# A change to a kernel

A Trainium2 kernel in raw Bass. Each change is traced through the code before it is run; then its result is given, and at the end why.

## The inputs

From the reference program:

~~~python
kernel_name = 'mk_flamingo_gated_d4_seqx_r8_6b99dd'
~~~

The reference program's inputs, by name, type and shape:

~~~text
x: float32 [8, 256, 128]
ctx_1024: float32 [8, 512, 128]
itok_BxS_8_8191: int32 [8, 256]
itok_BxS2_1_8191: int32 [8, 512]
mask_BxSxS2_if1: int32 [8, 256, 512]
mask_SxS2_bk0: bool [256, 512]
mask_BxS2_bk1: bool [8, 512]
g_xattn: float32 [4]
g_ffn: float32 [4]
L0_xattn_Wq: float32 [128, 128]
L0_xattn_bq: float32 [128]
L0_xattn_Wk: float32 [128, 128]
L0_xattn_bk: float32 [128]
L0_xattn_Wv: float32 [128, 128]
L0_xattn_bv: float32 [128]
L0_xattn_Wo: float32 [128, 128]
L0_xattn_bo: float32 [128]
L0_ffn_Wg: float32 [128, 8]
L0_ffn_W1: float32 [8, 128, 512]
L0_ffn_b1: float32 [8, 512]
L0_ffn_W2: float32 [8, 512, 128]
L0_ffn_b2: float32 [8, 128]
L1_xattn_w_query: float32 [128, 16, 64]
L1_xattn_b_query: float32 [16, 1, 64]
L1_xattn_w_value: float32 [128, 16, 64]
L1_xattn_b_value: float32 [16, 1, 64]
L1_xattn_w_key: float32 [128, 16, 64]
L1_xattn_b_key: float32 [16, 1, 64]
L1_xattn_w_projection: float32 [16, 128, 64]
L1_xattn_b_projection: float32 [1, 128]
L1_ffn_rhs: float32 [128, 128]
L2_xattn_W_q: float32 [128, 128]
L2_xattn_W_k: float32 [128, 128]
L2_xattn_W_v: float32 [128, 128]
L2_xattn_W_o: float32 [128, 128]
L2_ffn_router_W: float32 [128, 15]
L2_ffn_router_b: float32 [15]
L2_ffn_sW1: float32 [128, 128]
L2_ffn_sb1: float32 [128]
L2_ffn_sW2: float32 [128, 128]
L2_ffn_sb2: float32 [128]
L2_ffn_eW1: float32 [15, 128, 128]
L2_ffn_eb1: float32 [15, 128]
L2_ffn_eW2: float32 [15, 128, 128]
L2_ffn_eb2: float32 [15, 128]
L3_xattn_Wq: float32 [128, 128]
L3_xattn_bq: float32 [128]
L3_xattn_Wk: float32 [128, 128]
L3_xattn_bk: float32 [128]
L3_xattn_Wv: float32 [128, 128]
L3_xattn_bv: float32 [128]
L3_xattn_Wo: float32 [128, 128]
L3_xattn_bo: float32 [128]
L3_ffn_weight: float32 [128, 128]
L3_ffn_bias: float32 [128]
~~~

## The kernel

This version passes the check below. Parts that the changes do not touch are left out, as marked.

~~~python
from contextlib import ExitStack
import numpy as np
import concourse.bass as bass
from concourse import mybir
P = 128
B, S, S2, D = 8, 256, 512, 128
NTILE = B * S // P
QT = S // P
KT = S2 // P
CHUNK = 512
NCHUNK = B * S // CHUNK
HEADS = 16
BIG = 2.0 ** 100
LN_EPS = 1e-5
# ... lines 15 to 22 left out
class Phase:
    used = []
    def __init__(self, nc, name):
        self.nc, self.name, self.stack = nc, name, ExitStack()
# ... lines 27 to 31 left out
    def sb(self, name, shape, dt=F32):
        return self.stack.enter_context(self.nc.sbuf_tensor(f"{self.name}_{name}", shape, dt))
    def ps(self, name, shape, dt=F32):
        return self.stack.enter_context(self.nc.psum_tensor(f"{self.name}_{name}", shape, dt))
    def sem(self, name):
        handle = self.nc.alloc_semaphore(f"{self.name}_{name}")
        Phase.used.append(handle)
        return handle
# ... lines 40 to 49 left out
def load_phase(nc, io, res):
    with Phase(nc, "load") as ph:
# ... lines 52 to 54 left out
        res.qkv_in, res.ctx_in = ph.sem("qkv_in"), [ph.sem(f"ctx_in{i}") for i in range(CTX_LOADS)]
        x_in = [ph.sem(f"x_in{c}") for c in range(NCHUNK)]
        stats_done, aggr_done = ph.sem("stats_done"), ph.sem("aggr_done")
# ... lines 58 to 103 left out
def tile_stats(dve, res, t, n, base, stats_done, aggr_done):
    for k in range(n):
        tile = bass.ds(t + k, 1)
        dve.bn_stats(res.stats[:, tile, :].rearrange("p o s -> p (o s)"), res.X[:, tile, :].rearrange("p o d -> p (o d)")).then_inc(stats_done, 1)
    dve.wait_ge(stats_done, base + n)
    for k in range(n):
        tile = bass.ds(t + k, 1)
        dve.bn_aggr(res.mv[:, tile, :].rearrange("p o s -> p (o s)"), res.stats[:, tile, :].rearrange("p o s -> p (o s)")).then_inc(aggr_done, 1)
def norm_phase(nc, io, res, name, transposed=True, router=None):
    with Phase(nc, name) as ph:
        std = ph.sb("std", [P, NTILE])
        r0 = ph.sb("r0", [P, NTILE])
        rr = ph.sb("rr", [P, NTILE])
        rstd = ph.sb("rstd", [P, NTILE])
        var_eps = ph.sb("var_eps", [P, NTILE])
        psT = [ph.ps(f"psT{i}", [P, CHUNK]) for i in range(2)]
        var_done, std_done, newton = ph.sem("var_done"), ph.sem("std_done"), ph.sem("newton")
        xn_done, xn_pool, turned, copied = ph.sem("xn_done"), ph.sem("xn_pool"), ph.sem("turned"), ph.sem("copied")
# ... lines 122 to 191 left out
def layer0_attention(nc, io, res):
    scale = 1.0 / float(np.sqrt(L0_E))
# ... lines 194 to 198 left out
def attend_layer0(nc, io, res, outer, O, scale):
    n_chunks = B * S2 // CHUNK
    ctxT = res.ctxT
    LEAD = 4
# ... lines 203 to 208 left out
    with Phase(nc, "a0a") as ph:
# ... lines 210 to 242 left out
        res.stores = [(s, 96) for s in k_stored] + [(s, 16) for s in wk_stored + wv_stored]
# ... lines 244 to 257 left out
        with ph.block() as block:
            @block.gpsimd
            def _(pool):
# ... lines 261 to 263 left out
                def subtract(t, b):
# ... lines 265 to 312 left out
            def _(pe):
# ... lines 314 to 337 left out
                def bias(out, at, n):
# ... lines 339 to 508 left out
def project_out(nc, io, res, ph, O, wo_name, bo_name, gate, constants):
# ... lines 510 to 512 left out
    psT = [ph.ps(f"psT{i}", [P, CHUNK]) for i in range(2)]
    psY = [ph.ps(f"psY{i}", [P, CHUNK]) for i in range(2)]
    w_in, turned, copied, projected, added = (ph.sem(n) for n in ("w_in", "turned", "copied", "projected", "added"))
    stats_done, aggr_done, zeroed = ph.sem("stats_done"), ph.sem("aggr_done"), ph.sem("zeroed")
# ... lines 517 to 565 left out
ROW_HALVES = L0_CAPACITY // P
class QueueConstants:
    def __init__(self, ph):
        self.wg, self.iota = ph.sb("wg", [P, L0_EXPERTS]), ph.sb("iota", [P, L0_EXPERTS])
        self.tri_f, self.tri = ph.sb("tri_f", [P, P]), ph.sb("tri", [P, P], BF16)
        self.lane, self.tile_no = ph.sb("lane", [P, 1]), ph.sb("tile_no", [P, NTILE])
        self.place_f, self.place = ph.sb("place_f", [P, L0_CAPACITY]), ph.sb("place", [P, L0_CAPACITY], BF16)
# ... lines 573 to 580 left out
class Router:
    def __init__(self, ph, io, res, E, top_k, w_name, b_name, constants=None):
        self.constants = constants
        self.io, self.res, self.E, self.top_k, self.w_name, self.b_name = io, res, E, top_k, w_name, b_name
        self.wide = [P, NTILE, E]
        if constants:
            self.wg, self.iota = constants.wg, constants.iota
        else:
            self.wg, self.bg, self.iota = ph.sb("wg", [P, E]), ph.sb("bg", [P, E]), ph.sb("iota", [P, E])
        self.prob = ph.sb("prob", [P, NTILE, E])
        self.top, self.den, self.rec = ph.sb("top", [P, NTILE]), ph.sb("den", [P, NTILE]), ph.sb("rec", [P, NTILE])
        self.val, self.idx, self.idxf = ph.sb("val", [P, NTILE, 8]), ph.sb("idx", [P, NTILE, 8], U32), ph.sb("idxf", [P, NTILE, 8])
        self.onehot = ph.sb("onehot", [P, top_k, NTILE, E])
        self.psL = ph.ps("psL", [P, NTILE, E])
        self.w_in, self.logits, self.biased, self.topped, self.shifted, self.exped, self.summed, self.inverted, self.normed = (
            ph.sem(n) for n in ("router_in", "logits", "biased", "topped", "shifted", "exped", "summed", "inverted", "normed"))
        self.sorted_, self.indexed, self.floated, self.hot = (ph.sem(n) for n in ("sorted", "indexed", "floated", "hot"))
# ... lines 598 to 604 left out
        io, E, w_name, b_name = self.io, self.E, self.w_name, self.b_name
# ... lines 606 to 611 left out
    def scalar(self, act):
        act.wait_ge(self.shifted, 1)
        act.activation(self.prob[:], self.prob[:], ACT.Exp).then_inc(self.exped, 1)
    def vector(self, dve):
        wide, b_name, top_k = self.wide, self.b_name, self.top_k
        if not self.constants:
            dve.wait_ge(self.w_in, 48 if b_name else 32)
        dve.wait_ge(self.logits, NCHUNK)
        if b_name:
            dve.tensor_tensor(self.prob[:], self.psL[:], self.bg[:].unsqueeze(1).to_broadcast(wide), ALU.add).then_inc(self.biased, 1)
        else:
            dve.tensor_copy(self.prob[:], self.psL[:]).then_inc(self.biased, 1)
        dve.wait_ge(self.biased, 1)
        dve.tensor_reduce(self.top[:], self.prob[:], AX.X, ALU.max).then_inc(self.topped, 1)
        dve.wait_ge(self.topped, 1)
        dve.tensor_tensor(self.prob[:], self.prob[:], self.top[:].unsqueeze(2).to_broadcast(wide), ALU.subtract).then_inc(self.shifted, 1)
        dve.wait_ge(self.exped, 1)
        dve.tensor_reduce(self.den[:], self.prob[:], AX.X, ALU.add).then_inc(self.summed, 1)
        dve.wait_ge(self.summed, 1)
        dve.reciprocal(self.rec[:], self.den[:]).then_inc(self.inverted, 1)
        dve.wait_ge(self.inverted, 1)
        dve.tensor_tensor(self.prob[:], self.prob[:], self.rec[:].unsqueeze(2).to_broadcast(wide), ALU.mult).then_inc(self.normed, 1)
        dve.wait_ge(self.normed, 1)
        for t in range(NTILE):
            dve.max(self.val[:, t, :], self.prob[:, t, :]).then_inc(self.sorted_, 1)
        for t in range(NTILE):
            dve.wait_ge(self.sorted_, t + 1)
            dve.max_index(self.idx[:, t, :], self.val[:, t, :], self.prob[:, t, :]).then_inc(self.indexed, 1)
        dve.wait_ge(self.indexed, NTILE)
        dve.tensor_copy(self.idxf[:], self.idx[:]).then_inc(self.floated, 1)
        dve.wait_ge(self.floated, 1)
        for k in range(top_k):
            dve.tensor_tensor(self.onehot[:, k], self.iota[:].unsqueeze(1).to_broadcast(wide),
                              self.idxf[:, :, k:k + 1].to_broadcast(wide), ALU.is_equal).then_inc(self.hot, 1)
        dve.wait_ge(self.hot, top_k)
def layer0_experts(nc, io, res):
    E = L0_EXPERTS
# ... lines 649 to 659 left out
def queue_up(nc, io, res, ph, router, xn_dram, y_dram, weight, token, target):
    E, capacity = L0_EXPERTS, L0_CAPACITY
# ... lines 662 to 669 left out
    psT = ph.ps("psT", [P, E])
# ... lines 671 to 679 left out
    empty, away = ph.sb("empty", [P, ROW_HALVES, E]), ph.sb("away", [P, ROW_HALVES, E])
# ... lines 681 to 684 left out
    with ph.block() as block:
        @block.sync
        def _(sp):
            sp.dma_start(xn_dram.rearrange("(t p) d -> p t d", p=P), res.xn[:]).then_inc(xn_out, 16)
# ... lines 689 to 694 left out
        def _(act):
            act.copy(queue.tri[:], queue.tri_f[:]).then_inc(ones_cast, 1)
            act.copy(queue.place[:], queue.place_f[:]).then_inc(iota_cast, 1)
            router.scalar(act)
            act.wait_ge(router.hot, 2)
            act.copy(chose[:], onehot[:]).then_inc(ones_cast, 1)
# ... lines 701 to 724 left out
        def _(pool):
            pool.memset(zeros[:], 0.0).then_inc(zero_made, 1)
            pool.tensor_scalar(tile_one[:], queue.tile_no[:], 1.0, None, ALU.add).then_inc(rows_named, 1)
            for e in range(E):
                for half in range(ROW_HALVES):
                    pool.tensor_scalar(row_no[:, half, e:e + 1], queue.lane[:], float(2 * N_TOKENS + e * capacity + half * P + 2 * P), None,
# ... lines 731 to 738 left out
        def _(dve):
# ... lines 740 to 744 left out
            dve.reciprocal(inv[:], pair[:]).then_inc(step, 1)
# ... lines 746 to 750 left out
            dve.tensor_scalar(first[:], psT[:], float(capacity), None, ALU.min).then_inc(step, 1)
            dve.wait_ge(step, 6)
            for k in range(2):
# ... lines 754 to 763 left out
                dve.tensor_reduce(place[:, k], count[:, k], AX.X, ALU.add).then_inc(step, 1)
                dve.wait_ge(step, done + 2)
                dve.tensor_scalar(kept[:, k], place[:, k], float(capacity), None, ALU.is_le).then_inc(step, 1)
                dve.tensor_scalar(slot[:, k], place[:, k], 1.0, None, ALU.subtract).then_inc(step, 1)
# ... lines 768 to 779 left out
            dve.tensor_scalar(tile_rows[:], tiles, 1.0, 0.0, ALU.subtract, ALU.max).then_inc(step, 1)
# ... lines 781 to 783 left out
            dve.scalar_tensor_tensor(away[:], lane_rows[:], 2.0, second, ALU.mult, ALU.add).then_inc(step, 1)
# ... lines 785 to 787 left out
            dve.scalar_tensor_tensor(away[:], tiles, float(2 * P), away[:], ALU.mult, ALU.add).then_inc(step, 1)
            dve.wait_ge(step, done + 9)
            dve.tensor_tensor(away[:], away[:], empty[:], ALU.add).then_inc(step, 1)
            dve.wait_ge(step, done + 10)
            dve.tensor_scalar(target[:], away[:], float(2 * P), None, ALU.subtract).then_inc(row_made, 1)
            dve.wait_ge(row_made, 2)
def queued_experts(nc, io, res, xn_dram, y_dram, weight, token, target):
    E, H = L0_EXPERTS, L0_HIDDEN
    HC = H // P
    C = L0_CAPACITY
    AHEAD = 4
    with Phase(nc, "f0e") as ph:
# ... lines 800 to 808 left out
        psT = [ph.ps(f"psT{i}", [P, C]) for i in range(2)]
        psH = [ph.ps(f"psH{i}", [P, C]) for i in range(4)]
        psY = [ph.ps(f"psY{i}", [P, ROW_HALVES, D]) for i in range(2)]
        w_in, x_in = [ph.sem(f"w_in{i}") for i in range(2)], [ph.sem(f"x_in{e}") for e in range(E)]
        turned, x_copied, hidden, acted = ph.sem("turned"), ph.sem("x_copied"), ph.sem("hidden"), ph.sem("acted")
        made, y_copied, scattered = ph.sem("made"), ph.sem("y_copied"), ph.sem("scattered")
        y_in = [ph.sem(f"y_in{c}") for c in range(NCHUNK)]
        weighted, added, zeroed, stats_done, aggr_done = ph.sem("weighted"), ph.sem("added"), ph.sem("zeroed"), ph.sem("stats_done"), ph.sem("aggr_done")
        with ph.block() as block:
            @block.sync
            def _(sp):
# ... lines 820 to 827 left out
                for e in range(2, E):
                    sp.wait_ge(made, e - 1)
                    load(e, e % 2)
                sp.wait_ge(scattered, 16 * ROW_HALVES * E)
                for c in range(NCHUNK):
                    rows = y_dram[2 * c * CHUNK:2 * (c + 1) * CHUNK]
# ... lines 834 to 851 left out
            def _(pe):
                def turn(e):
# ... lines 854 to 856 left out
                    for r in range(ROW_HALVES):
                        last = pe.transpose(psT[e % 2][:, r * P:(r + 1) * P], xg[:, e, r, :], res.ident[:])
                    last.then_inc(turned, 1)
                turn(0)
                for e in range(E):
# ... lines 862 to 866 left out
                    for k in range(HC):
                        if e > 0:
                            pe.wait_ge(acted, (e - 1) * HC + k + 1)
                        pe.matmul(psH[k][:], w1[b][:, k * P:(k + 1) * P], xgT[b][:], start=True, stop=True).then_inc(hidden, 1)
                    if e >= 2:
                        pe.wait_ge(y_copied, e - 1)
                    for r in range(ROW_HALVES):
                        pe.matmul(psY[b][:, r, :], res.ones[:], b2[b][:], start=True, stop=False)
                        for k in range(HC):
                            pe.wait_ge(acted, e * HC + k + 1)
                            last = pe.matmul(psY[b][:, r, :], hT[b][:, k, r * P:(r + 1) * P], w2[b][:, k, :], start=False, stop=(k == HC - 1))
                    last.then_inc(made, 1)
            @block.scalar
            def _(act):
                for e in range(E):
                    b = e % 2
                    act.wait_ge(w_in[b], 64 * (e // 2 + 1))
                    if e >= 2:
                        act.wait_ge(made, e - 1)
                    for k in range(HC):
                        act.wait_ge(hidden, e * HC + k + 1)
                        act.activation(hT[b][:, k, :], psH[k][:], ACT.Gelu_apprx_tanh, bias=b1[b][:, k:k + 1]).then_inc(acted, 1)
                for c in range(NCHUNK):
                    act.wait_ge(y_in[c], 16)
                    for t in range(4 * c, 4 * c + 4):
                        last = act.activation(yg[:, t, 1, :], yg[:, t, 1, :], ACT.Copy, scale=weight[:, 1, t:t + 1])
                    last.then_inc(weighted, 1)
            @block.vector
            def _(dve):
                def copy_x(e):
                    dve.wait_ge(turned, e + 1)
                    if e >= 2:
                        dve.wait_ge(hidden, (e - 1) * HC)
                    dve.tensor_copy(xgT[e % 2][:], psT[e % 2][:]).then_inc(x_copied, 1)
# ... lines 901 to 903 left out
                for e in range(E):
                    if e + 1 < E:
                        copy_x(e + 1)
                    dve.wait_ge(made, e + 1)
                    dve.tensor_copy(y[:, e], psY[e % 2][:]).then_inc(y_copied, 1)
                for c in range(NCHUNK):
                    dve.wait_ge(y_in[c], 16)
                    for t in range(4 * c, 4 * c + 4):
                        dve.scalar_tensor_tensor(res.X[:, t, :], yg[:, t, 0, :], weight[:, 0, t:t + 1], res.X[:, t, :],
                                                 ALU.mult, ALU.add).then_inc(added, 1)
                    dve.wait_ge(added, 5 * c + 4)
                    dve.wait_ge(weighted, c + 1)
                    x = res.X[:, 4 * c:4 * c + 4, :]
                    dve.tensor_tensor(x, x, yg[:, 4 * c:4 * c + 4, 1, :], ALU.add).then_inc(added, 1)
                    dve.wait_ge(added, 5 * c + 5)
                    tile_stats(dve, res, 4 * c, 4, 4 * c, stats_done, aggr_done)
                dve.wait_ge(aggr_done, NTILE)
class SharedRouter(Router):
    def __init__(self, ph, io, res, combine):
        super().__init__(ph, io, res, 15, 3, "L2_router_W", "L2_router_b")
        self.combine = combine
        self.mask = ph.sb("mask", [P, NTILE, 15])
        self.shared_done, self.step = ph.sem("shared_done"), ph.sem("route_step")
    def shared(self, dve):
        dve.tensor_copy(self.combine[:, 0, :], self.res.gates[:, 6:7].to_broadcast([P, NTILE])).then_inc(self.shared_done, 1)
        dve.wait_ge(self.shared_done, 1)
    def vector(self, dve):
        super().vector(dve)
        mask, onehot, step = self.mask, self.onehot, self.step
        dve.tensor_tensor(mask[:], onehot[:, 0], onehot[:, 1], ALU.add).then_inc(step, 1)
        dve.wait_ge(step, 1)
        dve.tensor_tensor(mask[:], mask[:], onehot[:, 2], ALU.add).then_inc(step, 1)
        dve.wait_ge(step, 2)
        dve.scalar_tensor_tensor(self.combine[:, 1:, :].rearrange("p e t -> p t e"), mask[:], self.res.gates[:, 6:7], self.prob[:],
# ... lines 938 to 943 stand in the diff
        E = L2_EXPERTS
        self.w1, self.w2 = ph.sb("w1", [P, E, D]), ph.sb("w2", [P, E, D])
        self.b1, self.b2 = ph.sb("b1", [P, E]), ph.sb("b2", [E, D])
        self.weights_in = [ph.sem(f"weights_in{g}") for g in range(L2_LOADS)]
    def sync(self, sp):
        super().sync(sp)
        io, n = self.io, L2_EXPERTS // L2_LOADS
        sp.dma_start(self.b1[:], io["L2_b1"]).then_inc(self.weights_in[0], 16)
        sp.dma_start(self.b2[:], io["L2_b2"]).then_inc(self.weights_in[0], 16)
        for g in range(L2_LOADS):
            some = slice(n * g, n * g + n)
            sp.dma_start(self.w1[:, some, :], io["L2_W1"][some].rearrange("e d h -> d e h")).then_inc(self.weights_in[g], 16)
# ... lines 956 to 962 stand in the diff
        norm_phase(nc, io, res, "n5", router=router)
        with Phase(nc, "f2e") as ph:
            ahead = MaskConstants(ph, res.narrow, io, res.keys[LayerThree.keys])
            w1, w2, b1, b2, weights_in = router.w1, router.w2, router.b1, router.b2, router.weights_in
            stats_done, aggr_done = ph.sem("stats_done"), ph.sem("aggr_done")
            hT = [ph.sb(f"hT{i}", [P, NTILE * P]) for i in range(LEAD + 1)]
            cT = ph.sb("cT", [E, NTILE, P])
# ... lines 970 to 975 stand in the diff
                @block.tensor
                def _(pe):
                    def hide(e, c):
                        n = e * NCHUNK + c
                        if n >= H_RING:
                            pe.wait_ge(acted, n - H_RING + 1)
# ... lines 982 to 990 stand in the diff
                            last = pe.matmul(psY[m % 2][:, t, :], hT[e % (LEAD + 1)][:, (4 * c + t) * P:(4 * c + t + 1) * P], w2[:, e, :],
                                             start=True, stop=True)
                        last.then_inc(made, 1)
                    def turn_combine(c):
                        pe.wait_ge(router.step, 3)
                        if c >= 1:
                            pe.wait_ge(c_copied, c)
                        for t in range(4):
                            last = pe.transpose(psB[0:E, t, :], combine[:, :, 4 * c + t], res.ident[:])
                        last.then_inc(c_turned, 1)
                    def output_bias(c):
                        pe.wait_ge(c_copied, NCHUNK)
                        if c >= 1:
                            pe.wait_ge(b2_added, c)
                        for t in range(4):
                            last = pe.matmul(psB[:, t, :], cT[:, 4 * c + t, :], b2[:], start=True, stop=True)
                        last.then_inc(b2_made, 1)
# ... lines 1008 to 1022 stand in the diff
                        if e == 0:
                            act.wait_ge(weights_in[0], 64)
                        for c in range(NCHUNK):
                            n = e * NCHUNK + c
                            if e > LEAD:
                                act.wait_ge(made, (e - LEAD - 1) * NCHUNK + c + 1)
                            act.wait_ge(hidden, n + 1)
                            act.activation(hT[e % (LEAD + 1)][:, c * CHUNK:(c + 1) * CHUNK], psH[n % H_RING][:], ACT.Relu, bias=b1[:, e:e + 1]).then_inc(acted, 1)
                            if e == B2_TURN + LEAD:
                                act.wait_ge(c_turned, c + 1)
                                act.copy(cT[:, 4 * c:4 * c + 4, :], psB[0:E]).then_inc(c_copied, 1)
# ... lines 1034 to 1065 stand in the diff
HEAD_ROWS = len(COMBOS) * HEAD_E
GROUP_ROWS = 64
RUNS = ((0, 3), (3, 5), (5, 6))
N_COPIES = 6
RING = 3
V_COLS = 32
SLOT = HEAD_E + 1
QUAD = 4
QUADS = HEADS // QUAD
HALF = HEADS // 2
class LayerTwo:
    name, weights, keys, q_bias = "a2", "L2", 0, False
    scale = 1.0 / float(np.sqrt(HEAD_E))
    gate, sink, slopes = 2, 1.0, True
class LayerThree:
    name, weights, keys, q_bias = "a3", "L3", 1, True
    scale = float(D) ** -0.5
# ... lines 1083 to 1085 left out
class NarrowBuffers:
    def __init__(self, nc, ph):
        self.k_op = [ph.sb(f"k_op{i}", [P, PAIRS, S2], BF16) for i in range(RING)]
        self.q_op = [ph.sb(f"q_op{i}", [P, PAIRS, S], BF16) for i in range(RING)]
        self.values = [ph.sb(f"values{i}", [P, KT, HEADS, V_COLS]) for i in range(RING)]
        self.wq, self.wv, self.wo = ([ph.sb(f"{n}{i}", [P, D]) for i in range(2)] for n in ("wq", "wv", "wo"))
        self.bq, self.bv, self.bo = ph.sb("bq", [P, 1]), ph.sb("bv", [P, 1]), ph.sb("bo", [1, D])
        self.pos_scr = nc.dram_tensor("pos_parts", [B, 3, S2], BF16).ap()
    def load_keys(self, sp, ks, u, r, sem):
        one = bass.ds(u, 1)
        for j in range(2):
            for first, end in RUNS:
                rows_j = slice(j * GROUP_ROWS + first * HEAD_E, j * GROUP_ROWS + end * HEAD_E)
# ... lines 1099 to 1107 left out
class NarrowConstants:
    def __init__(self, ph, nb, keys):
        self.nb = nb
        self.slopes, self.slopes_b = ph.sb("slopes", [9, HEADS, S]), ph.sb("slopes_b", [9, HEADS, S], BF16)
        self.pos = ph.sb("pos", [B, S2], I32)
        self.posf, self.posr = ph.sb("posf", [B, S2]), ph.sb("posr", [B, S2])
        self.pos_parts = ph.sb("pos_parts", [B, 3, S2], BF16)
        self.const_in, self.filled, self.ones_set = (ph.sem(n) for n in ("const_in", "filled", "ones_set"))
        self.slopes_cut, self.pos_cut, self.placed, self.weights_in = (ph.sem(n) for n in ("slopes_cut", "pos_cut", "placed", "weights_in"))
        self.keys, self.ones_made, nb.first_keys = keys, ph.sem("ones_made"), ph.sem("first_keys")
    def sync(self, sp, io):
# ... lines 1119 to 1121 left out
        for i, w in enumerate(("L2", "L3")):
# ... lines 1123 to 1139 left out
    def scalar(self, act):
        act.wait_ge(self.const_in, 32)
        act.copy(self.slopes_b[:], self.slopes[:]).then_inc(self.slopes_cut, 1)
        act.wait_ge(self.slopes_cut, 1)
    def vector(self, dve):
        p0, p1, p2 = (self.pos_parts[:, k, :] for k in range(3))
        cut = self.pos_cut
        dve.wait_ge(self.const_in, 32)
        dve.tensor_copy(self.posf[:], self.pos[:]).then_inc(cut, 1)
        dve.wait_ge(cut, 1)
        dve.tensor_copy(p0, self.posf[:]).then_inc(cut, 1)
        dve.wait_ge(cut, 2)
        dve.tensor_tensor(self.posr[:], self.posf[:], p0, ALU.subtract).then_inc(cut, 1)
        dve.wait_ge(cut, 3)
        dve.tensor_copy(p1, self.posr[:]).then_inc(cut, 1)
        dve.wait_ge(cut, 4)
        dve.tensor_tensor(p2, self.posr[:], p1, ALU.subtract).then_inc(cut, 1)
    def gpsimd(self, pool):
        nb = self.nb
        for r in range(RING):
            for t in range(PAIRS):
                last = pool.memset(nb.k_op[r][:, t, :], 1.0)
            last.then_inc(self.ones_made, 1)
        for r in range(RING):
            for k in range(KT):
                for h in range(0, HEADS, QUAD):
                    last = pool.memset(nb.values[r][:, k, h:h + QUAD, :], 0.0)
            last.then_inc(self.filled, 1)
        pool.wait_ge(self.filled, RING)
        pool.wait_ge(self.ones_made, RING)
        for r in range(RING):
            for s in range(2):
                heads = nb.values[r][:].rearrange("p k (g s j) m -> p (k g) s j m", g=2, s=2)[:, :, s, :, s * SLOT + HEAD_E]
                pool.memset(heads, 1.0).then_inc(self.ones_set, 1)
        pool.wait_ge(self.ones_set, 2 * RING)
class MaskConstants:
    def __init__(self, ph, nb, io, keys):
        self.nb, self.io = nb, io
        self.tri_i, self.triT_i = ph.sb("tri_i", [P, QT, S2], U8), ph.sb("triT_i", [P, KT, S], U8)
        self.padT_i, self.pad_i = ph.sb("padT_i", [P, B, KT], U8), ph.sb("pad_i", [P, B, S2], U8)
        self.mask_in, self.mask_done = ph.sem("mask_in"), ph.sem("mask_done")
        self.keys, nb.first_keys = keys, ph.sem("first_keys")
    def gpsimd(self, pool):
        nb, io = self.nb, self.io
        pool.dma_start(self.tri_i[:], io["tri"].rearrange("(t p) k -> p t k", p=P)).then_inc(self.mask_in, 16)
        pool.dma_start(self.triT_i[:], io["triT"].rearrange("(t p) q -> p t q", p=P)).then_inc(self.mask_in, 16)
        pool.dma_start(self.padT_i[:], io["padT"]).then_inc(self.mask_in, 16)
        pool.dma_start(self.pad_i[:].rearrange("p b k -> p (b k)"), io["pad"].partition_broadcast(P)).then_inc(self.mask_in, 16)
        for r in range(RING):
            pool.memset(nb.k_op[r][:], 1.0).then_inc(self.mask_done, 1)
        pool.wait_ge(self.mask_done, RING)
        nb.load_keys(pool, self.keys, 0, 0, nb.first_keys)
        pool.wait_ge(self.mask_in, 64)
        pool.tensor_scalar(nb.tri[:], self.tri_i[:], BIG, None, ALU.mult).then_inc(self.mask_done, 1)
        pool.tensor_scalar(nb.triT[:], self.triT_i[:], BIG, None, ALU.mult).then_inc(self.mask_done, 1)
        pool.tensor_copy(nb.padT[:], self.padT_i[:]).then_inc(self.mask_done, 1)
        pool.tensor_copy(nb.pad[:], self.pad_i[:]).then_inc(self.mask_done, 1)
        pool.wait_ge(self.mask_done, RING + 4)
def narrow_attention(nc, io, res, cfg):
    rows = HEAD_ROWS + (9 if cfg.slopes else 0)
    with Phase(nc, cfg.name) as ph:
# ... lines 1201 to 1204 left out
        y = [ph.sb(f"y{i}", [P, CHUNK]) for i in range(2)]
        y_rest = ph.sb("y_rest", [P, CHUNK])
        y_parts = [ph.sb(f"y_parts{i}", [P, 3, CHUNK], BF16) for i in range(NCHUNK)]
# ... lines 1208 to 1229 left out
        psX = ph.ps("psX", [P, CHUNK])
        stats_done, aggr_done = ph.sem("stats_done"), ph.sem("aggr_done")
# ... lines 1232 to 1244 left out
        back_turned, back_copied, projected, added = (ph.sem(n) for n in ("back_turned", "back_copied", "projected", "added"))
# ... lines 1246 to 1260 left out
        with ph.block() as block:
            @block.sync
            def _(sp):
# ... lines 1264 to 1282 left out
                def maxima(v, r, half):
                    sp.wait_ge(max_split, (2 * v + half + 1) * n_split)
                    n = HALF // 2
                    for c in range(3):
                        for j in range(2):
                            at = j * GROUP_ROWS + rows + c
                            sp.dma_start(q_op[r][at:at + 1, half * n:(half + 1) * n, :].rearrange("o h (t q) -> o (h t) q", q=P),
                                         max_parts[half][j * n * QT:(j + 1) * n * QT, c, :]).then_inc(max_in[half], 16)
# ... lines 1291 to 1309 left out
            def _(pool):
                def masks(u, r, turn, first):
# ... lines 1312 to 1318 left out
                    else:
# ... lines 1320 to 1322 left out
                        pool.tensor_scalar(madd[r][:], madd[r][:], BIG, None, ALU.subtract).then_inc(masked, 1)
# ... lines 1324 to 1335 left out
            def _(pe):
                for n in range(NCHUNK):
                    if n >= 2:
                        pe.wait_ge(biased, n - 1)
                    pe.matmul(psM[n % 2][:], wq[:], res.xnT[:, n * CHUNK:(n + 1) * CHUNK], start=True, stop=True).then_inc(query_made, 1)
# ... lines 1341 to 1500 left out
            def _(dve):
# ... lines 1502 to 1516 left out
                def normalise(u):
                    dve.wait_ge(out_turned, u + 1)
                    turned = psX[:].rearrange("p (n j m) -> p n j m", n=4, j=4)
# ... lines 1520 to 1580 left out
WIDE_E = 64
# ... lines 1582 to 1584 left out
def layer1_attention(nc, io, res):
    scale = 1.0 / float(np.sqrt(WIDE_E))
# ... lines 1587 to 1589 left out
    with Phase(nc, "a1") as ph:
# ... lines 1591 to 1609 left out
        psQ, psT, psY = psX[:, 0:S], psX[0:HALF * QT, S:S + P], psX[:, S:2 * S]
# ... lines 1611 to 1619 left out
        projected, added = ph.sem("projected"), ph.sem("added")
        stats_done, aggr_done = ph.sem("stats_done"), ph.sem("aggr_done")
# ... lines 1622 to 1639 left out
        def place(p, j, t):
            half, p = p // (W_PAIRS // 2), p % (W_PAIRS // 2)
            return half * HALF * QT + (j * W_PAIRS // 2 + p) * QT + t
        with ph.block() as block:
# ... lines 1644 to 1857 left out
            def _(dve):
# ... lines 1859 to 1871 left out
                def maximum(v, r, p, t, first=False):
                    n = v * groups + 2 * p + t
                    dve.wait_ge(max_scored, 2 * n + 2)
                    for j in range(2):
                        at = place(p, j, t)
                        dve.tensor_reduce(mx[r][:, at:at + 1], max_bank(2 * p + t, j, first), AX.X, ALU.max).then_inc(max_read, 1)
                def step(v, r, turn, inner=False):
                    take_max, take_exp, finish = inner or v < B, inner or v >= 1, inner or v >= 2
                    first, before = not inner and v <= 1, 1 - r
                    for p in range(W_PAIRS):
# ... lines 1882 to 1891 left out
                        if not inner and v == B and p >= 1:
                            u = p - 1
                            dve.wait_ge(added, u + 1)
# ... lines 1895 to 1905 left out
                dve.wait_ge(added, B)
                tile_stats(dve, res, (B - 1) * QT, QT, (B - 1) * QT, stats_done, aggr_done)
                dve.wait_ge(aggr_done, NTILE)
ROUND = 1.5 * 2.0 ** 23
INT8_MAX = 127.0
def layer1_int8(nc, io, res):
    with Phase(nc, "q1") as ph:
# ... lines 1913 to 1924 left out
        psT = [ph.ps(f"psT{i}", [P, CHUNK]) for i in range(2)]
        psY = [ph.ps(f"psY{i}", [P, 4, D]) for i in range(2)]
        w_in, step, w_turned, w_copied = (ph.sem(n) for n in ("w_in", "step", "w_turned", "w_copied"))
        x_step, w_rounded, stats_done, aggr_done = (ph.sem(n) for n in ("x_step", "w_rounded", "stats_done", "aggr_done"))
        rounded, turned, copied, made, scaled, added = (ph.sem(n) for n in ("rounded", "turned", "copied", "made", "scaled", "added"))
        with ph.block() as block:
# ... lines 1931 to 1938 left out
            def _(dve):
                dve.tensor_reduce(x_max[:], res.xn[:], AX.X, ALU.max, apply_absolute_value=True).then_inc(step, 1)
                dve.wait_ge(w_in, 16)
                dve.tensor_reduce(w_max[:], wT[:], AX.X, ALU.max, apply_absolute_value=True).then_inc(step, 1)
# ... lines 1943 to 1946 left out
                dve.reciprocal(w_inv[:], w_scale[:]).then_inc(step, 1)
                dve.reciprocal(x_inv[:], x_scale[:]).then_inc(step, 1)
                dve.tensor_scalar(diag[:], res.ident[:], w_scale[:], None, ALU.mult).then_inc(step, 1)
# ... lines 1950 to 1953 left out
                dve.tensor_scalar(wr[:], wr[:], ROUND, INT8_MAX, ALU.subtract, ALU.min).then_inc(step, 1)
                dve.wait_ge(step, 10)
                dve.tensor_scalar(wr[:], wr[:], -INT8_MAX, None, ALU.max).then_inc(w_rounded, 1)
                for c in range(NCHUNK):
                    four = xr[:, 4 * c:4 * c + 4, :]
                    for t in range(4 * c, 4 * c + 4):
                        dve.tensor_scalar(xr[:, t, :], res.xn[:, t, :], x_inv[:, t:t + 1], ROUND, ALU.mult, ALU.add).then_inc(x_step, 1)
                    dve.wait_ge(x_step, 5 * c + 4)
                    dve.tensor_scalar(four, four, ROUND, INT8_MAX, ALU.subtract, ALU.min).then_inc(x_step, 1)
                    dve.wait_ge(x_step, 5 * c + 5)
                    dve.tensor_scalar(four, four, -INT8_MAX, None, ALU.max).then_inc(rounded, 1)
# ... lines 1965 to 1970 left out
                for c in range(NCHUNK):
                    dve.wait_ge(made, c + 1)
# ... lines 1973 to 1976 left out
                    for k in range(4):
                        t = 4 * c + k
                        dve.wait_ge(scaled, t + 1)
                        dve.tensor_tensor(res.X[:, t, :], res.X[:, t, :], tmp[t % 4][:], ALU.add).then_inc(added, 1)
                    dve.wait_ge(added, 4 * c + 4)
                    tile_stats(dve, res, 4 * c, 4, 4 * c, stats_done, aggr_done)
                dve.wait_ge(aggr_done, NTILE)
            @block.tensor
            def _(pe):
                pe.wait_ge(w_rounded, 1)
                pe.transpose(psW[:, 0:D], wr[:], res.ident[:])
                pe.matmul(psW[:, D:2 * D], res.ones[:], diag[:], start=True, stop=True).then_inc(w_turned, 1)
                def turn(c):
                    pe.wait_ge(rounded, c + 1)
                    if c >= 2:
                        pe.wait_ge(copied, c - 1)
                    for k in range(4):
                        last = pe.transpose(psT[c % 2][:, k * P:(k + 1) * P], xr[:, 4 * c + k, :], res.ident[:])
                    last.then_inc(turned, 1)
                turn(0)
                pe.wait_ge(w_copied, 2)
                for c in range(NCHUNK):
                    if c + 1 < NCHUNK:
                        turn(c + 1)
                    pe.wait_ge(copied, c + 1)
                    if c >= 2:
                        pe.wait_ge(scaled, 4 * (c - 1))
                    for k in range(4):
                        t = 4 * c + k
                        last = pe.matmul(psY[c % 2][:, k, :], xq[:, t * P:(t + 1) * P], wq[:], start=True, stop=True)
                    last.then_inc(made, 1)
            @block.scalar
            def _(act):
                for c in range(NCHUNK):
                    act.wait_ge(turned, c + 1)
                    act.copy(xq[:, c * CHUNK:(c + 1) * CHUNK], psT[c % 2][:]).then_inc(copied, 1)
                ahead.scalar(act)
def layer3_ternary(nc, io, res):
    with Phase(nc, "q3") as ph:
# ... lines 2016 to 2021 left out
        bias = ph.sb("bias", [P, D])
# ... lines 2023 to 2026 left out
        psS = ph.ps("psS", [P, CHUNK])
        psT = [ph.ps(f"psT{i}", [P, CHUNK]) for i in range(2)]
        psY = [ph.ps(f"psY{i}", [P, 4, D]) for i in range(2)]
        w_in, step, x_reduced, x_turned, x_topped, w_reduced, w_summed = (
            ph.sem(n) for n in ("w_in", "step", "x_reduced", "x_turned", "x_topped", "w_reduced", "w_summed"))
        rounded, ternary, turned, copied, made, scaled, added = (
            ph.sem(n) for n in ("rounded", "ternary", "turned", "copied", "made", "scaled", "added"))
        with ph.block() as block:
            @block.sync
            def _(sp):
                sp.dma_start(w[:], io["L3_wT"]).then_inc(w_in, 16)
                sp.dma_start(bias[:], io["L3_bias"].partition_broadcast(P)).then_inc(w_in, 16)
            @block.vector
            def _(dve):
                dve.tensor_reduce(x_abs[:], res.xn[:], AX.XY, ALU.max, apply_absolute_value=True).then_inc(x_reduced, 1)
                dve.wait_ge(w_in, 32)
                dve.tensor_reduce(w_abs[:], w[:], AX.X, ALU.add, apply_absolute_value=True).then_inc(w_reduced, 1)
                dve.wait_ge(x_turned, 1)
                dve.tensor_reduce(x_top[:], psS[0:1, 0:P], AX.X, ALU.max).then_inc(x_topped, 1)
# ... lines 2046 to 2051 left out
                dve.reciprocal(x_inv[:], x_scale[:]).then_inc(step, 1)
# ... lines 2053 to 2056 left out
                dve.tensor_tensor(wq[:], over[:], under[:], ALU.subtract).then_inc(ternary, 1)
                dve.tensor_scalar(bias[:], bias[:], res.gates[:, 7:8], None, ALU.mult).then_inc(step, 1)
                dve.tensor_scalar(xr[:], res.xn[:], x_inv[:], ROUND, ALU.mult, ALU.add).then_inc(step, 1)
                dve.wait_ge(step, 10)
                dve.tensor_scalar(xr[:], xr[:], ROUND, INT8_MAX, ALU.subtract, ALU.min).then_inc(step, 1)
                dve.wait_ge(step, 11)
                dve.tensor_scalar(xr[:], xr[:], -INT8_MAX - 1.0, None, ALU.max).then_inc(rounded, 1)
                for c in range(NCHUNK):
                    dve.wait_ge(made, c + 1)
                    for k in range(4):
                        t = 4 * c + k
                        dve.scalar_tensor_tensor(tmp[k % 2][:], psY[c % 2][:, k, :], out_scale[:], bias[:],
                                                 ALU.mult, ALU.add).then_inc(scaled, 1)
                        dve.wait_ge(scaled, t + 1)
                        dve.tensor_tensor(res.X[:, t, :], res.X[:, t, :], tmp[k % 2][:], ALU.add).then_inc(added, 1)
                dve.wait_ge(added, NTILE)
            @block.tensor
            def _(pe):
                pe.wait_ge(x_reduced, 1)
                pe.transpose(psS[0:1, 0:P], x_abs[:], res.ident[:]).then_inc(x_turned, 1)
# ... lines 2077 to 2081 left out
                for c in range(NCHUNK):
                    if c >= 2:
                        pe.wait_ge(copied, c - 1)
                    for k in range(4):
                        last = pe.transpose(psT[c % 2][:, k * P:(k + 1) * P], xr[:, 4 * c + k, :], res.ident[:])
                    last.then_inc(turned, 1)
                pe.wait_ge(ternary, 1)
                for c in range(NCHUNK):
                    pe.wait_ge(copied, c + 1)
                    if c >= 2:
                        pe.wait_ge(scaled, 4 * (c - 1))
                    for k in range(4):
                        t = 4 * c + k
                        last = pe.matmul(psY[c % 2][:, k, :], xq[:, t * P:(t + 1) * P], wq[:], start=True, stop=True)
                    last.then_inc(made, 1)
            @block.scalar
            def _(act):
                for c in range(NCHUNK):
                    act.wait_ge(turned, c + 1)
                    act.copy(xq[:, c * CHUNK:(c + 1) * CHUNK], psT[c % 2][:]).then_inc(copied, 1)
def more_layouts(a, io):
    split = lambda w: w.reshape(w.shape[0], D // L0_E, L0_E).transpose(0, 2, 1)
    order = ((0, 0), (0, 1), (1, 0), (2, 0), (1, 1), (2, 1))
    wide_w = [split(io[f"L0_W{w}T"]) for w in "qkv"]
    wide_b = [split(io[f"L0_b{w}"][None]) for w in "qkv"]
    io["L0_w_qkv"] = np.concatenate([wide_w[k][:, e] for k, e in order], axis=1)
    twice = ((0, 0), (0, 1)) + tuple(x for x in order[2:] for _ in range(2))
# ... lines 2109 to 2119 left out
    io["L2_b1"] = shared("sb1", "eb1").T.copy()
# ... lines 2121 to 2142 left out
def build(nc, io):
    res = Resident()
    with Phase(nc, "res") as ph:
        res.X = ph.sb("X", [P, NTILE, D])
        res.xn = ph.sb("xn", [P, NTILE, D])
        res.xnT = ph.sb("xnT", [P, NTILE * P])
        res.stats, res.mv = ph.sb("stats", [P, NTILE, 6]), ph.sb("mv", [P, NTILE, 2])
        res.gates = ph.sb("gates", [P, 8])
        res.ident = ph.sb("ident", [P, P])
        res.identb = ph.sb("identb", [P, P], BF16)
        res.ones = ph.sb("ones", [P, P])
        res.onesb = ph.sb("onesb", [P, P], BF16)
        with Phase(nc, "ahead") as pa:
# ... lines 2156 to 2159 left out
            res.keys = [nc.dram_tensor(f"keys{i}", [B, 2, 3, HEAD_E, PAIRS, S2], BF16).ap() for i in (2, 3)]
# ... lines 2161 to 2163 left out
            with Phase(nc, "l0") as pl:
# ... lines 2165 to 2168 left out
                norm_phase(nc, io, res, "n0")
# ... lines 2170 to 2172 left out
            norm_phase(nc, io, res, "n2")
            layer1_attention(nc, io, res)
        Phase.clear_used(nc)
        with Phase(nc, "narrow") as pn:
            res.narrow = NarrowBuffers(nc, pn)
            norm_phase(nc, io, res, "n3", transposed=False)
            layer1_int8(nc, io, res)
            norm_phase(nc, io, res, "n4")
            narrow_attention(nc, io, res, LayerTwo)
            Phase.clear_used(nc)
# ... lines 2183 to 2189 stand in the diff
        layer3_ternary(nc, io, res)
        store_phase(nc, io, res)
def layouts(inputs):
    a = {k: np.asarray(v) for k, v in inputs.items()}
    tr = lambda w: np.ascontiguousarray(w.T)
    io = {
        "x": a["x"].reshape(B * S, D),
        "ctxT": np.ascontiguousarray(a["ctx_1024"].reshape(B * S2, D).T),
        "g_xattn": a["g_xattn"], "g_ffn": a["g_ffn"],
# ... lines 2199 to 2209 left out
        io[name] = io[name].reshape(D, PAIRS, 2, HEAD_E).transpose(0, 2, 3, 1).reshape(D, D)
    for name in ("L3_bq", "L3_bk"):
        io[name] = io[name].reshape(PAIRS, 2, HEAD_E).transpose(1, 2, 0).reshape(D)
# ... lines 2213 to 2219 left out
    io = {n: nc.dram_tensor(f"in_{n}", v.shape, mybir.dt.from_np(v.dtype), kind="ExternalInput").ap() for n, v in arrays.items()}
# ... lines 2221 to 2224 left out
~~~

## The check

Each version is built for the chip and then run in the instruction-level simulator with its race detector on. The run must end, and the outputs must be finite and agree with the reference within bounds. A version can fail by a data race, a semaphore race, a deadlock, NaN or inf, wrong values, a read of memory that it has not written, or a refusal by the build. The simulator fills memory that was never written with NaN and refuses most reads of bytes that still belong to an earlier tile. The race detector takes semaphore waits and drains, with what follows from them, as order. Queue order serves between TensorE's matmuls and transposes, except in the row-tile case below; on another engine it does not order a compute instruction's write after an earlier compute instruction's read, whatever the distance. It also counts as data races, when nothing orders them, two engines on one PSUM bank and 32-partition quadrant, reads included; two matmuls from different row tiles of one tiling mode into one bank and quadrant; and two Pool instructions in which different Q7 cores both read or both write the same 16 partitions, the cores being counted from each operand's start partition. A wait on an engine's compute instruction covers its earlier compute instructions. Most reads of SBUF or PSUM bytes last written under another tensor's name are refused, padding included.

## Change 1, to the kernel above

~~~diff
--- before.py
+++ after.py
@@ -938,6 +938,53 @@
                                  ALU.mult, ALU.mult).then_inc(step, 1)
         dve.wait_ge(step, 3)
 L2_EXPERTS, L2_LOADS = 16, 4
+class NormTail:
+    def __init__(self, ph, res, psT):
+        self.res, self.psT = res, psT
+        self.var, self.r0, self.rr, self.half, self.rstd, self.away = (
+            ph.sb(f"tail_{n}", [P, NTILE]) for n in ("var", "r0", "rr", "half", "rstd", "away"))
+        self.newton, self.shifted, self.by_act, self.by_pool = (ph.sem(f"tail_{n}") for n in ("newton", "shifted", "by_act", "by_pool"))
+        self.turned, self.copied = ph.sem("tail_turned"), ph.sem("tail_copied")
+    def vector(self, dve, c):
+        newton, four = self.newton, slice(4 * c, 4 * c + 4)
+        var, r0, rr, half, rstd = (a[:, four] for a in (self.var, self.r0, self.rr, self.half, self.rstd))
+        mean, variance = self.res.mv[:, four, 0], self.res.mv[:, four, 1]
+        dve.tensor_scalar(var, variance, LN_EPS, None, ALU.add).then_inc(newton, 1)
+        dve.wait_ge(newton, 6 * c + 1)
+        dve.reciprocal(r0, var).then_inc(newton, 1)
+        dve.tensor_scalar(self.away[:, four], mean, -1.0, None, ALU.mult).then_inc(newton, 1)
+        dve.wait_ge(newton, 6 * c + 3)
+        dve.tensor_tensor(rr, r0, r0, ALU.mult).then_inc(newton, 1)
+        dve.wait_ge(newton, 6 * c + 4)
+        dve.scalar_tensor_tensor(half, rr, -0.5, var, ALU.mult, ALU.mult).then_inc(newton, 1)
+        dve.wait_ge(newton, 6 * c + 5)
+        dve.scalar_tensor_tensor(rstd, half, 1.5, r0, ALU.add, ALU.mult).then_inc(newton, 1)
+    def gpsimd(self, pool, c):
+        res = self.res
+        pool.wait_ge(self.newton, 6 * c + 6)
+        for t in (4 * c + 2, 4 * c + 3):
+            pool.tensor_scalar(res.xn[:, t, :], res.X[:, t, :], res.mv[:, t, 0:1], self.rstd[:, t:t + 1],
+                               ALU.subtract, ALU.mult).then_inc(self.by_pool, 1)
+    def scalar(self, act, c):
+        res = self.res
+        act.wait_ge(self.newton, 6 * c + 6)
+        for t in (4 * c, 4 * c + 1):
+            act.activation(res.xn[:, t, :], res.X[:, t, :], ACT.Identity, bias=self.away[:, t:t + 1]).then_inc(self.shifted, 1)
+        for k in range(2):
+            t = 4 * c + k
+            act.wait_ge(self.shifted, 2 * c + k + 1)
+            act.activation(res.xn[:, t, :], res.xn[:, t, :], ACT.Copy, scale=self.rstd[:, t:t + 1]).then_inc(self.by_act, 1)
+    def tensor(self, pe, c):
+        if c >= 2:
+            pe.wait_ge(self.copied, c - 1)
+        pe.wait_ge(self.by_act, 2 * c + 2)
+        pe.wait_ge(self.by_pool, 2 * c + 2)
+        for k in range(4):
+            last = pe.transpose(self.psT[c % 2][:, k * P:(k + 1) * P], self.res.xn[:, 4 * c + k, :], self.res.ident[:])
+        last.then_inc(self.turned, 1)
+    def copy(self, act, c):
+        act.wait_ge(self.turned, c + 1)
+        act.copy(self.res.xnT[:, c * CHUNK:(c + 1) * CHUNK], self.psT[c % 2][:]).then_inc(self.copied, 1)
 class DenseRouter(SharedRouter):
     def __init__(self, ph, io, res, combine):
         super().__init__(ph, io, res, combine)
@@ -956,7 +1003,9 @@
             sp.dma_start(self.w2[:, some, :], io["L2_W2"][some].rearrange("e h d -> h e d")).then_inc(self.weights_in[g], 16)
 def layer2_experts(nc, io, res):
     E = L2_EXPERTS
-    LEAD, H_RING, B2_TURN = 3, 3, 6
+    LEAD, H_RING, B2_TURN, LAST = 3, 3, 6, 3
+    whole = E - LAST
+    order = [(e, c) for e in range(whole) for c in range(NCHUNK)] + [(e, c) for c in range(NCHUNK) for e in range(whole, E)]
     with Phase(nc, "f2") as outer:
         combine = outer.sb("combine", [P, E, NTILE])
         router = DenseRouter(outer, io, res, combine)
@@ -970,6 +1019,7 @@
             psH = [ph.ps(f"psH{i}", [P, CHUNK]) for i in range(H_RING)]
             psY = [ph.ps(f"psY{i}", [P, 4, D]) for i in range(2)]
             psB = ph.ps("psB", [P, 4, D])
+            norm = NormTail(ph, res, psH[0:2])
             hidden, acted, made, added = (ph.sem(n) for n in ("hidden", "acted", "made", "added"))
             c_turned, c_copied, b2_made, b2_added = (ph.sem(n) for n in ("c_turned", "c_copied", "b2_made", "b2_added"))
             with ph.block() as block:
@@ -982,9 +1032,8 @@
                         if c == 0 and e % (E // L2_LOADS) == 0:
                             pe.wait_ge(weights_in[e * L2_LOADS // E], 64 if e == 0 else 32)
                         pe.matmul(psH[n % H_RING][:], w1[:, e, :], res.xnT[:, c * CHUNK:(c + 1) * CHUNK], start=True, stop=True).then_inc(hidden, 1)
-                    def give(e, c):
-                        m = e * NCHUNK + c
-                        pe.wait_ge(acted, m + 1)
+                    def give(m, e, c):
+                        pe.wait_ge(acted, e * NCHUNK + c + 1)
                         if m >= 2:
                             pe.wait_ge(added, m - 1)
                         for t in range(4):
@@ -1008,15 +1057,19 @@
                     for e in range(LEAD):
                         for c in range(NCHUNK):
                             hide(e, c)
-                    for e in range(E):
-                        for c in range(NCHUNK):
-                            give(e, c)
-                            if e + LEAD < E:
-                                hide(e + LEAD, c)
-                            if e == B2_TURN:
-                                turn_combine(c)
-                            if e == B2_TURN + 1:
-                                output_bias(c)
+                    for m, (e, c) in enumerate(order):
+                        give(m, e, c)
+                        if e + LEAD < E:
+                            hide(e + LEAD, c)
+                        if e == B2_TURN:
+                            turn_combine(c)
+                        if e == B2_TURN + 1:
+                            output_bias(c)
+                        if e == E - 1 and c >= 1:
+                            if c == 1:
+                                pe.wait_ge(acted, E * NCHUNK)
+                            norm.tensor(pe, c - 1)
+                    norm.tensor(pe, NCHUNK - 1)
                 @block.scalar
                 def _(act):
                     def hide(e):
@@ -1034,32 +1087,38 @@
                     router.scalar(act)
                     for e in range(E):
                         hide(e)
+                    for c in range(NCHUNK):
+                        norm.scalar(act, c)
+                        if c >= 1:
+                            norm.copy(act, c - 1)
+                    norm.copy(act, NCHUNK - 1)
                 @block.vector
                 def _(dve):
                     router.shared(dve)
                     router.vector(dve)
-                    for e in range(E):
-                        for c in range(NCHUNK):
-                            m = e * NCHUNK + c
-                            dve.wait_ge(made, m + 1)
-                            for k in range(4):
-                                t = 4 * c + k
-                                last = dve.scalar_tensor_tensor(res.X[:, t, :], psY[m % 2][:, k, :], combine[:, e, t:t + 1],
-                                                                res.X[:, t, :], ALU.mult, ALU.add)
-                            last.then_inc(added, 1)
-                            if e == B2_TURN + 1:
-                                dve.wait_ge(b2_made, c + 1)
-                                dve.wait_ge(added, m + 1)
-                                x = res.X[:, 4 * c:4 * c + 4, :]
-                                dve.tensor_tensor(x, psB[:], x, ALU.add).then_inc(b2_added, 1)
-                            if e == E - 1:
-                                dve.wait_ge(added, m + 1)
-                                tile_stats(dve, res, 4 * c, 4, 4 * c, stats_done, aggr_done)
-                    dve.wait_ge(aggr_done, NTILE)
+                    for m, (e, c) in enumerate(order):
+                        dve.wait_ge(made, m + 1)
+                        for k in range(4):
+                            t = 4 * c + k
+                            last = dve.scalar_tensor_tensor(res.X[:, t, :], psY[m % 2][:, k, :], combine[:, e, t:t + 1],
+                                                            res.X[:, t, :], ALU.mult, ALU.add)
+                        last.then_inc(added, 1)
+                        if e == B2_TURN + 1:
+                            dve.wait_ge(b2_made, c + 1)
+                            dve.wait_ge(added, m + 1)
+                            x = res.X[:, 4 * c:4 * c + 4, :]
+                            dve.tensor_tensor(x, psB[:], x, ALU.add).then_inc(b2_added, 1)
+                        if e == E - 1:
+                            dve.wait_ge(added, m + 1)
+                            tile_stats(dve, res, 4 * c, 4, 4 * c, stats_done, aggr_done)
+                            dve.wait_ge(aggr_done, 4 * c + 4)
+                            norm.vector(dve, c)
                 @block.gpsimd
                 def _(pool):
                     pool.wait_ge(router.step, 3)
                     ahead.gpsimd(pool)
+                    for c in range(NCHUNK):
+                        norm.gpsimd(pool, c)
 HEAD_E = D // HEADS
 PAIRS = HEADS // 2
 COMBOS = ((0, 0), (0, 1), (0, 2), (1, 0), (1, 1), (2, 0))
@@ -2183,7 +2242,6 @@
             with Phase(nc, "masks") as pm:
                 res.narrow.add_masks(pm)
                 layer2_experts(nc, io, res)
-                norm_phase(nc, io, res, "n6")
                 narrow_attention(nc, io, res, LayerThree)
         Phase.clear_used(nc)
         norm_phase(nc, io, res, "n7", transposed=False)
~~~

### Trace

1. The diff in order.
   - Hunk 1 adds `NormTail`: six SBUF tensors `[P, NTILE]`, six semaphores, a borrowed `psT` pair, and per-chunk methods for DVE, Pool, ACT and PE.
   - Hunk 2 adds `LAST = 3`, `whole = 13` and `order`: e-major for e 0..12, then c-major for e 13..15.
   - Hunk 3 builds `norm` on `psH[0:2]`.
   - Hunk 4 gives `give` an explicit m, with its acted wait still counted by e and c.
   - Hunk 5 walks `order` on PE and adds the transposes.
   - Hunk 6 adds the ACT tail.
   - Hunk 7 walks `order` on DVE, adds `norm.vector` and a Pool tail, and drops the final `aggr_done` wait.
   - Hunk 8 removes `norm_phase(... "n6")`.

2. Expert order. For m 0..51, m = 4e + c as before. Then m = 52, 53, 54 are (13,0), (14,0), (15,0); 55..57 are c = 1; the last, 63, is (15,3). `hide(e + LEAD, c)` runs only for e ≤ 12, so n still goes 12..63 in order, and its wait `acted >= n - 2` matches ACT's order. `give(54, 15, 0)` waits for acted 61, the activation numbered 15·4+0+1. A middle trip, m = 30 at (7,2), waits for acted 31. Indices agree.

3. Does ACT's ring count survive the reorder? ACT waits `made >= (e - 4) * NCHUNK + c + 1`. Its largest case, e = 15, c = 3, asks for 48, which is (11,3), still in the e-major part. Experts 13, 14, 15 use hT[1], hT[2], hT[3], and nothing overwrites these afterwards. psY is m % 2 on both PE and DVE, with `added >= m - 1` before reuse. This closes.

4. PSUM. psH takes 3 banks, psY 2, psB 1 and the router's psL 1, and no new tensor is allocated. The transposes write psH[0] first at (15,1), after `pe.wait_ge(acted, E * NCHUNK)`, which is 64, so ACT has read all of psH. The third writes psH[0] again after `copied >= 1`, the fourth psH[1] after `copied >= 2`. At those times ACT reads the other bank. No bank conflict.

5. Can PE, ACT and DVE block each other?
   - `norm.scalar(0)` needs newton 6, after m = 54; `norm.scalar(1)` needs newton 12, after m = 57.
   - PE issues `give(57)` before `norm.tensor(0)`, which needs by_act 2 and by_pool 2.
   - ACT then does `copy(0)` on turned 1. `scalar(2)` needs m = 60, which PE gives after `tensor(0)`.
   - `tensor(1)` comes after m = 60 and needs by_act 4, already produced by `scalar(1)`.
   - `tensor(2)` follows m = 63 and needs copied 1 and by_act 6.
   - `tensor(3)` needs by_act 8 from `scalar(3)`, which needs newton 24 from m = 63, and copied 2 from `copy(1)`.

   Pool reaches its tail after its own mask_done wait. No cycle exists.

6. Semaphores. newton gains six per chunk, all from DVE: waits 6c+1, 6c+3, 6c+4 and 6c+5 precede each dependent read. At c = 2 they are 13, 15, 16, 17, and consumers wait for 18. shifted gains two per chunk on ACT, and its waits 2c+1 and 2c+2 precede each in-place scale. by_pool and by_act each have one producer. No wait can be met by a different set of increments.

7. Data order. `res.mv` is read after `aggr_done >= 4c + 4`. `res.X` chunk c gets its last write at (15,c), and ACT and Pool read it behind newton 6c+6, which covers DVE's earlier work. xn tiles 4c and 4c+1 belong to ACT, 4c+2 and 4c+3 to Pool. `copy` overwrites xnT after turned, and turned follows every hide matmul on PE. All new tensors are written before they are read.

8. Operands. Pool touches only SBUF, starting at partition 0. ACT takes a `[P, 1]` bias and a `[P, 1]` scale, forms that the Trainium skill's ScalarE page allows. Six tensors add 384 bytes per partition. The removed norm phase held seven semaphores, the new tail six.

9. The end of the block. The last `copy` increments copied to 4, and no printed instruction waits for 4. narrow_attention's PE then reads `res.xnT`. Whether `ph.block()` drains the engines on exit stands in lines left out (40 to 49), so no finding can rest on it; it stays a lesser risk.

10. What does `norm.vector` compute? The lines are `dve.reciprocal(r0, var)`, then rr = r0², `half = rr * -0.5 * var` and `rstd = (half + 1.5) * r0`. The last two form one Newton step for 1/sqrt(var) from the seed r0. The step is right for a seed close to 1/sqrt(var), yet the seed here is 1/var: no square root is taken anywhere in `NormTail`. Substituting, rstd = (1.5 − 0.5/var)/var.

11. Sizes of that error.
    - var = 1 gives 1, exact.
    - var = 1.2 gives 0.903 against 0.913, about 1% low.
    - var = 2 gives 0.625 against 0.707, 12% low.
    - var = 3 gives 0.444 against 0.577, 23% low.
    - var = 0.5 gives 1.0 against 1.414; below 1/3 the sign flips.

    Near var = 1 + d the error is about 0.375·d². X is the residual stream after the first layers' attention and expert sums, and even unit-variance data over 128 elements scatters by about 0.125 in sample variance. No printed line brings X back to unit variance.

12. Does the error reach the output? xnT feeds `pe.matmul(psM[n % 2][:], wq[:], res.xnT...)`, the queries of LayerThree. Keys come from `res.keys`, prepared beforehand. So the error rescales query logits per row, the query bias staying unscaled, and reaches X through softmax and the gate. That damps it: with `scale = float(D) ** -0.5` and 8-wide heads, logits may be small. Input statistics, gates and bounds are not printed, so a pass within tolerance remains possible.

13. Weighing. Synchronisation, rings, banks and operand rules close. The riskiest ordering is the unwaited last `copy`, which depends on unseen block-exit code. The certain departure is arithmetic: rstd is not the inverse square root unless var is close to 1. The values stay finite, since var is raised by LN_EPS and should not be tiny. The forecast is finite wrong values, with a real chance that softmax damping and the gate keep the difference within bounds.

Verdict before the run: it gives wrong values (chance of passing: 45 in 100).

### Result

The version failed with a data race.

~~~text
RaceCondition: Single-core race (core 0)
READ(res_X) without proper synchronization with prior op WRITE(res_X) which is DVE instruction #2156, but this READ is only synchronized with DVE instructions through #2155.
Prior Instruction I-13723 : DVE TensorScalarPtr wait:S[f2e_made]>=53 out=[dt.float32@res_X_set:[[2048, 128], [1, 128]]] in=[dt.float32@f2e_psY0_set:[[512, 128], [1, 128]], dt.float32@f2_combine_set+208:[[256, 128], [1, 1]], dt.float32@res_X_set:[[2048, 128], [1, 128]]] op0=AluOpType.mult reverse0=False op1=AluOpType.add reverse1=False apply_transpose=False is_tensor_scalar_addr=False is_scalar_tensor_tensor=True is_tensor_tensor_scan=False negate_second_output=False 
Current Instruction I-13728 : DVE TensorScalarPtr wait:S[f2e_made]>=54 out=[dt.float32@res_X_set:[[2048, 128], [1, 128]]] in=[dt.float32@f2e_psY1_set:[[512, 128], [1, 128]], dt.float32@f2_combine_set+224:[[256, 128], [1, 1]], dt.float32@res_X_set:[[2048, 128], [1, 128]]] op0=AluOpType.mult reverse0=False op1=AluOpType.add reverse1=False apply_transpose=False is_tensor_scalar_addr=False is_scalar_tensor_tensor=True is_tensor_tensor_scan=False negate_second_output=False 
~~~

## Trying a fix

The message pairs DVE #2156, I-13723, made >= 53, `combine` offset 208 = 13·16, with I-13728, made >= 54, offset 224 = 14·16. They are tile 0 of (13,0), m = 52, and of (14,0), m = 53. The second reads the `res.X` tile that the first writes. Its `made` wait reaches back through `give(53, ...)`, which waited `added >= 52`, so it covers DVE only through m = 51, #2155. Expert-major order put accumulations of one chunk four trips apart; the change's c-major tail of `order` makes them adjacent, and DVE queue order does not serve. A repair must order m behind m - 1 whenever `e > whole`, in all four chunks. A DVE wait `added >= m` does that and keeps the order, while a stricter PE wait would also hold back psY.

~~~diff
--- before.py
+++ after.py
@@ -1099,4 +1099,6 @@
                     for m, (e, c) in enumerate(order):
                         dve.wait_ge(made, m + 1)
+                        if e > whole:
+                            dve.wait_ge(added, m)
                         for k in range(4):
                             t = 4 * c + k
~~~

Trip m - 1 raises `added` to m on its last instruction, so the wait covers all four tiles before they are read, and it needs nothing from PE, so no deadlock arises. Expert 13's trips follow their chunk's previous write by at least four trips and are already covered. The remaining risk is the seed 1/var in `NormTail`: its error may pass within bounds or show as wrong values. The unwaited last `copy` is a lesser risk. Chance of passing: 62 in 100.

The patched version gave wrong values.

~~~text
output 0 (8, 256, 128): relative error 2.812e-02 (under 2e-2 is asked for); farthest at (3, 151, 35): 3.8281426429748535 for 1.2978696823120117
~~~

### A second try, on top of the first

The first race is gone: the run ended, and a fault that it had hidden shows, relative error 2.812e-02 against 2e-2. `NormTail.vector` seeds its single Newton step with `dve.reciprocal(r0, var)`, so `rr` = 1/var², `half` = -0.5/var and `rstd` = (1.5 - 0.5/var)/var. That is 1/sqrt(var) only at var = 1; at var = 2 it gives 0.625 for 0.707. One step cannot bring such a seed home. Steps 10 and 11 of the trace found this. The scaled rows reach `res.xnT` and LayerThree's queries. A repair has to take the square root that the change dropped. ACT can write sqrt(var) into `rr` before the reciprocal: `rr` is free until `newton >= 6c + 3`, and more Newton steps from 1/var would not converge for var below 1/3.

~~~diff
--- before.py
+++ after.py
@@ -946,4 +946,5 @@
         self.newton, self.shifted, self.by_act, self.by_pool = (ph.sem(f"tail_{n}") for n in ("newton", "shifted", "by_act", "by_pool"))
         self.turned, self.copied = ph.sem("tail_turned"), ph.sem("tail_copied")
+        self.rooted = ph.sem("tail_rooted")
     def vector(self, dve, c):
         newton, four = self.newton, slice(4 * c, 4 * c + 4)
@@ -952,5 +953,6 @@
         dve.tensor_scalar(var, variance, LN_EPS, None, ALU.add).then_inc(newton, 1)
         dve.wait_ge(newton, 6 * c + 1)
-        dve.reciprocal(r0, var).then_inc(newton, 1)
+        dve.wait_ge(self.rooted, c + 1)
+        dve.reciprocal(r0, rr).then_inc(newton, 1)
         dve.tensor_scalar(self.away[:, four], mean, -1.0, None, ALU.mult).then_inc(newton, 1)
         dve.wait_ge(newton, 6 * c + 3)
@@ -968,4 +970,7 @@
     def scalar(self, act, c):
         res = self.res
+        four = slice(4 * c, 4 * c + 4)
+        act.wait_ge(self.newton, 6 * c + 1)
+        act.activation(self.rr[:, four], self.var[:, four], ACT.Sqrt).then_inc(self.rooted, 1)
         act.wait_ge(self.newton, 6 * c + 6)
         for t in (4 * c, 4 * c + 1):
~~~

With r0 near 1/sqrt(var) the Newton step yields the inverse root. The `newton` counts stay six per chunk, and ACT already waited for this chunk's DVE work in `norm.scalar(c)`, whose place after `give(4 * c + ...)` closes no cycle. DVE overwrites `rr` only after the wait that covers its reciprocal. One semaphore is added, no SBUF. The remaining risks are another source of error and the unwaited last `copy`. Chance of passing: 84 in 100.

The patched version passed the check.

The passing run confirms both repairs together: ordered accumulation and a root before the reciprocal; it was not run on a chip. The patch cures both faults and keeps the reorder; DVE now also waits for ACT's root in each chunk. In the second forecast, "`give(4 * c + ...)`" is false: chunk c ends at m = 54 + 3c. "the square root that the change dropped" guesses at left-out `norm_phase` lines.

## Why change 1 failed

By the check, DVE queue order does not order a read after a write; the old reuse distance of four trips kept the `added` chain sufficient. The second rule is numerical: one Newton step needs a seed near the inverse root.

On a chip the race's harm is unclear: the Trainium skill's VectorE page says DRAIN does not make a same-engine read-after-write safe, yet in its measured cases one intervening DVE op removes the stale read. Here three others intervene.

The trace in hindsight. Step 3 holds for the rings but stopped short. It closed with "`added >= m - 1` before reuse", checking only psY. The same bound should have been applied to `res.X[:, t, :]`, which each trip reads and writes. Step 2 had already listed (13,0), (14,0), (15,0) in succession; with m = 53 the bound gives 52, one short of the trip before. Step 7 considered only the last write at (15,c) against ACT and Pool, never one DVE accumulation against the next. Step 13 then drew the false conclusion that "Synchronisation, rings, banks and operand rules close", named the last `copy` as the riskiest ordering, and forecast finite wrong values where the run stopped at a race.

Steps 10 and 11 found a real second fault, which the race hid. With the race cured, the first try's run gave a relative error of 2.812e-02 against the 2e-2 asked for, so the damping that step 12 hoped for was not enough. The patched version writes the `ACT.Sqrt` of var into `rr`, takes its reciprocal as the seed, and passes.

Step 1 also miscounts the hunks: its 6 and 7 are one hunk, and the diff has seven.

To carry over. When a loop that accumulates in place is reordered, recompute for each pair of trips on the same tile how far back the existing waits prove completion, on the same VectorE queue too; a chain that covers trip m-2 protects a reuse distance of two or more but not of one.
